# A change to a kernel

A Trainium2 kernel in raw Bass. Each change is traced through the code before it is run; then its result is given, and at the end why.

## The inputs

From the reference program:

~~~python
kernel_name = 'mk_adaln_d2_jaxref_r8_3db664'
~~~

The reference program's inputs, by name, type and shape:

~~~text
L0_attn_x: float32 [32, 256, 128]
L0_attn_Wq: float32 [128, 128]
L0_attn_Wk: float32 [32, 128]
L0_attn_Wv: float32 [32, 128]
L0_attn_Wo: float32 [128, 128]
L0_attn_E: float32 [255, 8]
L0_ffn_Wg: float32 [16, 128]
L0_ffn_W1: float32 [16, 128, 128]
L0_ffn_b1: float32 [16, 128]
L0_ffn_W2: float32 [16, 128, 128]
L0_ffn_b2: float32 [16, 128]
L0_ffn_W3: float32 [16, 128, 128]
L0_ffn_b3: float32 [16, 128]
L0_c: float32 [32, 128]
L0_wmod: float32 [128, 768]
L1_attn_W_in: float32 [512, 128]
L1_attn_conv_w: float32 [256, 1, 4]
L1_attn_conv_b: float32 [256]
L1_attn_W_x: float32 [40, 256]
L1_attn_W_dt: float32 [256, 8]
L1_attn_b_dt: float32 [256]
L1_attn_A_log: float32 [256, 16]
L1_attn_D_param: float32 [256]
L1_attn_W_out: float32 [128, 256]
L1_ffn_weight: float32 [128, 128]
L1_ffn_aux_weight1: float32 [128, 128]
L1_ffn_aux_weight2: float32 [128, 128]
L1_ffn_bias: float32 [128]
L1_c: float32 [32, 128]
L1_wmod: float32 [128, 768]
~~~

## The kernel

This version passes the check below. Parts that the changes do not touch are left out, as marked.

~~~python
from contextlib import ExitStack
import concourse.bass as bass
from concourse import mybir
F32 = mybir.dt.float32
BF16 = mybir.dt.bfloat16
I32 = mybir.dt.int32
ALU = mybir.AluOpType
ACT = mybir.ActivationFunctionType
AX_X = mybir.AxisListType.X
P = 128
B, T, D = 32, 256, 128
PAIRS = B // 2
TOK = 2 * T
TILES = TOK // P
# ... lines 15 to 25 left out
ALL_CHUNKS = CHUNKS * PAIRS
ALL_GROUPS = GROUPS * PAIRS
# ... lines 28 to 31 left out
NE, NG, TOPK, TOPG, ROUTE_SCALE = 16, 4, 4, 2, 2.5
WROWS = 32
WB = 3
BPARTS = 3
DI, NH, NS, DTR, KC = 256, 2, 16, 8, 4
DC = 16
SG = 2
BATCHES = 32
HB = 6
RING = 4
# ... lines 42 to 48 stand in the diff
    ("wo_x", (P, G * D)), ("e_shift", (QB * HD, NB * T)), ("wg_t", (P, NE)), ("w1_t", (P, NE * P)),
    ("w3_t", (P, NE * P)), ("w2_t", (P, NE * P)), ("b1_r", (1, NE * P)), ("b3_c", (P, NE)), ("b2_r", (WROWS, D)),
    ("one_of", (BPARTS, BPARTS)), ("c_t", (P, 2 * B)), ("wmod", (P, 2 * 6 * D)), ("win_t", (P, 2 * DI)),
    ("conv_w", (P, NH * KC)), ("conv_b", (P, NH)), ("wx_bc", (P, NH * 2 * NS)), ("wx_dt", (DTR, DI)),
    ("wdt_t", (DTR, DI)), ("b_dt", (P, NH)), ("a_log", (P, FETCHES * SG)), ("d_par", (P, NH)),
    ("wout_t", (P, NH * D)), ("ffn_w_t", (P, D)), ("ffn_a1", (P, D)), ("ffn_a2", (P, D)), ("ffn_b", (P, 1)),
    ("ident", (P, P)), ("mask_d", (P, G * QB)), ("sel_r", (P, P)), ("tie", (P, NG * NG)), ("sel_d", (P, 2 * 32)),
]
def build(nc, dram, out, q_rows, w_rows_d, dt_rows, bc_rows):
    ctx = ExitStack()
    with ctx:
# ... lines 60 to 63 left out
        bank = [ctx.enter_context(nc.psum_tensor(f"bank{k}", [P, 512], F32)) for k in range(8)]
# ... lines 65 to 84 left out
        ident = sb("ident", [P, P])
# ... lines 86 to 96 left out
        w_sb = ke[96:128, 1536:2048]
# ... lines 98 to 105 left out
        x_a = sb("x_a", [P, TILES, D])
# ... lines 107 to 125 left out
        w_bc = sb("w_bc", [P, WB, TOK])
        y_b = sb("y_b", [P, TOK])
        xn_s = y_b[:, :].rearrange("p (t d) -> p t d", t=TILES)
        x_b = sb("x_b", [P, 2, TILES, D])
# ... lines 130 to 159 left out
        we = sb("we", [P, TILES, WROWS])
        def ln_buffers(name, xn, s_done):
            return dict(st=sb("st_" + name, [P, TILES, 6]), mv=sb("mv_" + name, [P, TILES, 2]), sd=sb("sd_" + name, [P, TILES]),
                        rstd=sb("rstd_" + name, [P, TILES]), nw=sb("nw_" + name, [P, TILES]), xn=xn,
                        s_st=sem(name + "_st"), s_mv=sem(name + "_mv"), s_nw=sem(name + "_nw"), s_rstd=sem(name + "_rstd"),
                        s_xn=sem(name + "_xn"), s_tr=sem(name + "_tr"), s_h=s_done)
        a_h, b_h, n_h, f_h = sem("a_h"), sem("b_h"), sem("n_h"), sem("f_h")
        LN_A = ln_buffers("a", xn_a, a_h)
        LN_B = ln_buffers("b", xn_b, b_h)
        LN_S = ln_buffers("n", xn_s, n_h)
        LN_F = ln_buffers("f", xn_f, f_h)
# ... lines 171 to 177 left out
        ffn_w_t, ffn_a1, ffn_a2, ffn_m1 = (x_b[:, 0, k, :] for k in range(4))
# ... lines 179 to 184 left out
        loads = [("wq_t", flat(wq_t)), ("wk_t", flat(wk_t)), ("wv_t", flat(wv_t)), ("c_t", c_t), ("wmod", wmod),
                 ("conv_w", flat(conv_w)), ("conv_b", flat(conv_b)), ("wx_dt", wx_dt), ("wdt_t", wdt_t), ("b_dt", flat(b_dt)),
                 ("a_log", flat(neg_a)), ("d_par", flat(d_par)), ("ffn_w_t", ffn_w_t), ("ffn_a1", ffn_a1),
                 ("ffn_a2", ffn_a2), ("ffn_b", flat(ffn_b)), ("ident", flat(ident))]
# ... lines 189 to 195 left out
        with nc.Block() as block:
# ... lines 197 to 201 left out
            def _(pool):
                nc.gpsimd.memset(we[:, :, :], 0.0)
# ... lines 204 to 220 left out
            def _(act):
# ... lines 222 to 225 left out
                for k in range(NH):
                    nc.scalar.activation(w_dtx[:, k, :], bank[1 + k][:, 0:DI], ACT.Copy)
                act.wait_ge(s_m1, 1)
                nc.scalar.activation(ffn_m1, bank[3][:, 0:D], ACT.Copy).then_inc(s_m1c, 1)
                act.wait_ge(s_wc, 1)
                nc.scalar.activation(ffn_w[:, :], bank[4][:, 0:D], ACT.Copy)
            @block.vector
            def _(dve):
                nc.vector.memset(ones, 1.0)
                dve.wait_ge(loaded, LOADED)
                nc.vector.tensor_scalar(conv_b[:, :], conv_b[:, :], 0.5, None, ALU.mult)
                dve.wait_ge(s_nega, 1)
                nc.vector.tensor_scalar(neg_a[:, :], neg_a[:, :], -1.0, None, ALU.mult)
                dve.wait_ge(s_mod, 1)
                n = 0
                for m in range(12):
# ... lines 242 to 246 left out
                    else:
                        nc.vector.tensor_scalar(sgn, src, 0.0, 2.0, ALU.is_ge, ALU.mult).then_inc(s_modv, 1)
                        nc.vector.tensor_scalar(mod[:, m, :], src, -1.0, None, ALU.mult).then_inc(s_modv, 1)
# ... lines 250 to 255 left out
                        nc.vector.scalar_tensor_tensor(mod[:, m, :], sgn, -1.0, mod[:, m, :], ALU.add, ALU.mult).then_inc(s_modv, 1)
# ... lines 257 to 260 left out
        q_out = sem("q_out")
# ... lines 262 to 264 left out
        a_s, a_max, a_exp, a_t, a_tc, a_pv, a_ao, a_inv, a_dg, a_r, a_on = (
            sem("a_" + n) for n in ("s", "max", "exp", "t", "tc", "pv", "ao", "inv", "dg", "r", "on"))
        a_wo, a_y, a_back, a_res = (sem("a_" + n) for n in ("wo", "y", "back", "res"))
        m_logit, m_exp, m_ch, m_wt, m_cp, m_out = (sem("m_" + n) for n in ("logit", "exp", "ch", "wt", "cp", "out"))
        m_in = [sem(f"m_in{k}") for k in range(WB)]
        m_g, m_t, m_a, m_u, m_b, m_p, m_w2 = (sem("m_" + n) for n in ("g", "t", "a", "u", "b", "p", "w2"))
        b_y, b_back, b_x = sem("b_y"), sem("b_back"), sem("b_x")
# ... lines 272 to 279 left out
        f_o, f_y, f_bk, f_x3, f_m, f_t, f_g, f_x = (sem("f_" + n) for n in ("o", "y", "bk", "x3", "m", "t", "g", "x"))
        o_out = [sem(f"o_out{k}") for k in range(2)]
        loaded_e, b2_done = sem("loaded_e"), sem("b2_done")
        def scale_of(m, p, b):
            return mod[:, m, 2 * p + b:2 * p + b + 1]
        def half(ap, b):
            return ap[:, b * T:(b + 1) * T]
        def tile(ap, t):
            return ap[:, t * P:(t + 1) * P]
# ... lines 289 to 297 stand in the diff
        def chunk_due(lag, st):
            n, rest = divmod(st - lag, 4)
            return n if rest == 0 and 0 <= n < ALL_CHUNKS else None
        def group_due(lag, st):
            n, rest = divmod(st - lag, GROUP_STEPS)
# ... lines 303 to 309 stand in the diff
            return (p, BATCH_AT.index(rest)) if rest in BATCH_AT and 0 <= p < PAIRS else None
        def groups_valued(st):
            return max(0, min(ALL_GROUPS, (st - 1 - VALUES) // GROUP_STEPS + 1))
        def ln_stats_vector(dve, L, x, p):
            if p:
                dve.wait_ge(L["s_xn"], p)
            for t in range(TILES):
                last = nc.vector.bn_stats(L["st"][:, t, :], x[:, t, :])
            last.then_inc(L["s_st"], 1)
            dve.wait_ge(L["s_st"], p + 1)
# ... lines 320 to 327 stand in the diff
            nc.gpsimd.tensor_scalar(v, L["mv"][:, :, 1], EPS, None, ALU.add).then_inc(L["s_nw"], 1)
            pool.wait_ge(L["s_nw"], n + 1)
            nc.gpsimd.tensor_scalar(y.bitcast(I32), v.bitcast(I32), -0.5, float(ROOT_SEED), ALU.mult, ALU.add).then_inc(L["s_nw"], 1)
            n += 2
            for k in range(ROOT_STEPS):
                pool.wait_ge(L["s_nw"], n)
                nc.gpsimd.tensor_tensor(t, v, y, ALU.mult).then_inc(L["s_nw"], 1)
                pool.wait_ge(L["s_nw"], n + 1)
                nc.gpsimd.tensor_tensor(t, t, y, ALU.mult).then_inc(L["s_nw"], 1)
# ... lines 337 to 361 stand in the diff
            for t in range(TILES):
                last = nc.tensor.transpose(tile(dst, t), L["xn"][:, t, :], ident[:, :])
            last.then_inc(L["s_tr"], 1)
        def ln_out_scalar(act, L, p, shift, scale, src, h):
            act.wait_ge(L["s_tr"], p + 1)
            for b in range(2):
                last = nc.scalar.activation(half(h, b), half(src, b), ACT.Identity, bias=scale_of(shift, p, b),
# ... lines 369 to 374 left out
        def back_tensor(y, dst, done):
            for t in range(TILES):
                last = nc.tensor.transpose(tile(dst, t), tile(y, t), ident[:, :])
            last.then_inc(done, 1)
        def a_turned_tensor(pe, p, st):
            if groups_valued(st):
# ... lines 381 to 389 stand in the diff
            ln_out_scalar(act, LN_A, p, SA, CA, bank[3], h_a)
        def a_keys_tensor(pe, p):
            pe.wait_ge(a_h, p + 1)
            nc.tensor.matmul(bank[3][96:128, :], wk_t[:, :], h_a[:, :], start=True, stop=True).then_inc(a_k, 1)
        def a_keys_scalar(act, p):
            act.wait_ge(a_k, p + 1)
# ... lines 396 to 398 left out
            nc.scalar.activation(k_t[p % 2], bank[3][96:128, :], ACT.Copy).then_inc(a_kc, 1)
# ... lines 400 to 404 left out
        def a_values_in_scalar(act, p):
# ... lines 406 to 408 left out
            nc.scalar.activation(v_s[:, p % 2, :, :], bank[3][:, 0:TILES * KROWS].rearrange("p (t c) -> p t c", t=TILES),
                                 ACT.Copy).then_inc(a_vc, 1)
# ... lines 411 to 415 left out
        def a_query_scalar(act, p):
            act.wait_ge(a_q, p + 1)
            nc.scalar.activation(q_tok[:, :, :], tokens(bank[3]), ACT.Copy, scale=(1.0 / HD) ** 0.5).then_inc(a_qc, 1)
        def a_store_sync(sp, p):
# ... lines 420 to 424 left out
            sp.dma_start(q_rows.rearrange("(t q) c -> q t c", q=P), q_tok[:, :, :]).then_inc(q_out, 16)
        def a_scatter_sync(sp, p, b, k):
            sp.wait_ge(q_out, 16 * (p + 1))
# ... lines 428 to 477 left out
        def a_turn_tensor(pe, n):
# ... lines 479 to 481 left out
            for kh in range(2):
                for k in range(2):
                    last = nc.tensor.transpose(tile(bank[2], 2 * kh + k), probs[:, n % 2, k, kh * P:(kh + 1) * P], ident[:, :])
            last.then_inc(a_t, 1)
        def a_turn_scalar(act, n):
# ... lines 487 to 490 left out
            nc.scalar.activation(probs_t[:, :, i0:i0 + 2, :].rearrange("p k i c -> p k (i c)"),
                                 bank[2][:, :].rearrange("p (k c) -> p k c", k=2), ACT.Copy).then_inc(a_tc, 1)
        def a_values_tensor(pe, n):
            p, g = divmod(n, GROUPS)
            pe.wait_ge(a_tc, CPG * (n + 1))
            if n:
                pe.wait_ge(a_on, n)
            if g == 0:
# ... lines 499 to 511 stand in the diff
                    last = nc.tensor.matmul(
                        bank[3][32 * r:32 * r + 32, :].rearrange("p (i g a) -> p i g a", g=G, a=QB),
                        v_s[:, p % 2, 2 * (g // 2) + kh, :], pt[:, kh, :, :, :, r], start=(kh == 0), stop=(kh == 1))
            last.then_inc(a_pv, 1)
        def a_values_scalar(act, n):
            act.wait_ge(a_pv, n + 1)
            if n:
                act.wait_ge(a_on, n)
            nc.scalar.activation(ao_raw[:, :], bank[3][:, :], ACT.Copy).then_inc(a_ao, 1)
        def a_inverse_vector(dve, n):
# ... lines 522 to 527 left out
            nc.vector.tensor_tensor(dg[:, :, :], rinv[:, cols].unsqueeze(2).broadcast_to([P, BPG, G * QB]),
                                    mask_d[:, :].unsqueeze(1).broadcast_to([P, BPG, G * QB]), ALU.mult).then_inc(a_dg, 1)
# ... lines 530 to 534 left out
        def a_scale_vector(dve, n):
            dve.wait_ge(a_r, n + 1)
            if n >= 2 and n % 2 == 0:
                dve.wait_ge(a_wo, n // 2)
            cols = slice(BPG * (n % 2), BPG * (n % 2 + 1))
            nc.vector.tensor_tensor(ao[:, cols, :, :].rearrange("p i g a -> p (i g a)"), ao_raw[:, :], bank[3][:, :],
# ... lines 541 to 546 stand in the diff
            last.then_inc(a_wo, 1)
        def a_out_scalar(act, p, b):
            act.wait_ge(a_wo, 2 * p + b + 1)
            nc.scalar.activation(half(y_a, b), half(bank[3], b), ACT.Identity, bias=0.0, scale=scale_of(GA, p, b)).then_inc(a_y, 1)
        def a_back_tensor(pe, p):
            pe.wait_ge(a_y, 2 * p + 2)
            back_tensor(y_a, bank[3], a_back)
        def a_end_vector(dve, p):
            dve.wait_ge(a_back, p + 1)
            dve.wait_ge(xr_in, 16 * (p + 1))
            if p >= 2:
                dve.wait_ge(b_x, p - 1)
            nc.vector.tensor_tensor(x1[:, p % 2, :, :], x_res[:, :, :], tokens(bank[3]), ALU.add).then_inc(a_res, 1)
        def b_stats_vector(dve, p):
            dve.wait_ge(a_res, p + 1)
            ln_stats_vector(dve, LN_B, x1[:, p % 2, :, :], p)
        def b_turned_tensor(pe, p):
            pe.wait_ge(a_res, p + 1)
            ln_tensor(pe, LN_B, bank[3], p)
        def b_norm_scalar(act, p):
            act.wait_ge(a_back, p + 1)
            ln_norm_scalar(act, LN_B, x1[:, p % 2, :, :], p)
        def b_turned_scalar(act, p):
            if p >= 2:
                act.wait_ge(m_u, NE * (p - 1))
            ln_out_scalar(act, LN_B, p, SB, CB, bank[3], h_b[:, p % 2, :])
# ... lines 573 to 577 left out
        def m_logits_scalar(act, p):
            act.wait_ge(m_logit, p + 1)
            if p:
                act.wait_ge(m_ch, ROUTE_STEPS * p)
            nc.scalar.activation(gate[:, :, :].rearrange("p t e -> p (t e)"), bank[3][:, 0:TILES * NE], ACT.Exp,
                                 scale=-1.0).then_inc(m_exp, 1)
        def m_route_vector(dve, p, k):
# ... lines 585 to 588 left out
            if ROUTE_STEPS * p + k:
                dve.wait_ge(m_ch, ROUTE_STEPS * p + k)
# ... lines 591 to 606 left out
            elif k == 4:
                nc.vector.tensor_tensor(ties[:, :, :, :].rearrange(flat_g), ties[:, :, :, :].rearrange(flat_g),
                                        tie[:, :].unsqueeze(1).broadcast_to([P, TILES, NG * NG]), ALU.mult).then_inc(m_ch, 1)
# ... lines 610 to 615 left out
            elif k == 8:
                nc.vector.tensor_tensor(masked[:, :, :].rearrange(flat_e, g=NG), score[:, :, :].rearrange(flat_e, g=NG), open_,
                                        ALU.mult).then_inc(m_ch, 1)
# ... lines 619 to 634 left out
            elif k == 14:
                nc.vector.scalar_tensor_tensor(equal[:, :, :], prefix[:, :, :], TOPK + 0.5, equal[:, :, :], ALU.is_lt,
                                               ALU.mult).then_inc(m_ch, 1)
            elif k == 15:
                nc.vector.tensor_tensor(picked[:, :, :], picked[:, :, :], equal[:, :, :], ALU.add).then_inc(m_ch, 1)
            elif k == 16:
                nc.vector.tensor_tensor(picked[:, :, :], picked[:, :, :], score[:, :, :], ALU.mult).then_inc(m_ch, 1)
            elif k == 17:
                nc.vector.tensor_reduce(few[:, :], picked[:, :, :], AX_X, ALU.add).then_inc(m_ch, 1)
            elif k == 18:
                nc.vector.reciprocal(few[:, :], few[:, :]).then_inc(m_ch, 1)
            elif k == 19:
# ... lines 647 to 665 stand in the diff
                for k in range(WB):
                    sp.wait_ge(m_in[k], 16 * len(range(k, NE * p, WB)))
            sp.dma_start(w_rows_d, w_sb[0:NE, :]).then_inc(m_out, 16)
        def m_fetch_sync(sp, p, e):
            n = NE * p + e
            if e == 0:
                sp.wait_ge(m_out, 16 * (p + 1))
            if n >= WB:
                sp.wait_ge(m_p, n - WB + 1)
# ... lines 675 to 689 stand in the diff
            nc.tensor.matmul(bank[4][:, :], w1_t[:, e, :], h_b[:, p % 2, :], start=False, stop=True).then_inc(m_g, 1)
        def m_tanh_scalar(act, p, e):
            n = NE * p + e
            act.wait_ge(m_g, n + 1)
            if n >= 2:
                act.wait_ge(m_a, n - 1)
            nc.scalar.activation(th[:, n % 2, :], bank[4][:, :], ACT.Tanh, scale=0.5).then_inc(m_t, 1)
        def m_silu_vector(dve, p, e):
            n = NE * p + e
            dve.wait_ge(m_t, n + 1)
            if n >= 3:
                dve.wait_ge(m_w2, n - 2)
            nc.vector.scalar_tensor_tensor(zh[:, n % 3, :], th[:, n % 2, :], 1.0, bank[4][:, :], ALU.add, ALU.mult).then_inc(m_a, 1)
# ... lines 703 to 705 left out
        def m_up_vector(dve, p, e):
# ... lines 707 to 709 left out
            nc.vector.scalar_tensor_tensor(zh[:, n % 3, :], bank[4][:, :], b3_c[:, e:e + 1], zh[:, n % 3, :],
                                           ALU.add, ALU.mult).then_inc(m_b, 1)
        def m_weigh_gpsimd(pool, p, e):
            n = NE * p + e
            pool.wait_ge(m_b, n + 1)
            pool.wait_ge(m_in[n % WB], 16 * (n // WB + 1))
            nc.gpsimd.tensor_tensor(zh[:, n % 3, :], zh[:, n % 3, :], w_bc[:, n % WB, :], ALU.mult).then_inc(m_p, 1)
        def m_down_tensor(pe, p, e):
            n = NE * p + e
            pe.wait_ge(m_p, n + 1)
            nc.tensor.matmul(bank[5][:, :], w2_t[:, e, :], zh[:, n % 3, :], start=False, stop=(e == NE - 1)).then_inc(m_w2, 1)
        def m_end_scalar(act, p):
            act.wait_ge(m_w2, NE * (p + 1))
# ... lines 723 to 729 stand in the diff
            if p >= 2:
                dve.wait_ge(o_out[p % 2], 16 * (p // 2))
            nc.vector.tensor_tensor(x_b[:, p % 2, :, :], x1[:, p % 2, :, :], tokens(bank[4]), ALU.add).then_inc(b_x, 1)
        def s_stats_vector(dve, p):
            dve.wait_ge(b_x, p + 1)
            ln_stats_vector(dve, LN_S, x_b[:, p % 2, :, :], p)
        def s_norm_scalar(act, p):
            act.wait_ge(b_back, p + 1)
# ... lines 738 to 743 stand in the diff
                act.wait_ge(s_dbx, BATCHES * p)
                act.wait_ge(s_da, BATCHES * p)
            ln_out_scalar(act, LN_S, p, 6 + SA, 6 + CA, bank[4], h_s)
        def s_in_x_tensor(pe, p, h):
            pe.wait_ge(n_h, p + 1)
            if h:
# ... lines 750 to 759 left out
        def s_conv_vector(dve, p, h, back):
            a, x = (ap.rearrange("p (b t) -> p b t", b=2) for ap in (acc[:, h, :], bank[6][:, :]))
            if back == 0:
# ... lines 763 to 765 left out
                nc.vector.tensor_scalar(a, x, conv_w[:, h, KC - 1:KC], None, ALU.mult).then_inc(s_cv, 1)
            elif back < KC:
                dve.wait_ge(s_cv, KC * (2 * p + h) + back)
                nc.vector.scalar_tensor_tensor(a[:, :, back:], x[:, :, 0:T - back], conv_w[:, h, KC - 1 - back:KC - back],
                                               a[:, :, back:], ALU.mult, ALU.add).then_inc(s_cv, 1)
            else:
                dve.wait_ge(s_cv, KC * (2 * p + h + 1))
                nc.vector.tensor_scalar(act_z[:, h, :], acc[:, h, :], 0.5, conv_b[:, h:h + 1], ALU.mult, ALU.add).then_inc(s_cz, 1)
# ... lines 774 to 776 left out
        def s_silu_vector(dve, p, h):
# ... lines 778 to 781 left out
            nc.vector.scalar_tensor_tensor(x_conv[:, h, :], act_t[:, h, :], 1.0, act_z[:, h, :], ALU.add, ALU.mult).then_inc(s_xc, 1)
# ... lines 783 to 787 left out
        def s_zgate_vector(dve, p, h):
# ... lines 789 to 791 left out
            nc.vector.scalar_tensor_tensor(z_gate[:, h, :], gz_t[:, h, :], 1.0, bank[7][:, :], ALU.add, ALU.mult).then_inc(s_zg, 1)
# ... lines 793 to 811 left out
        def s_rows_scalar(act, p):
# ... lines 813 to 815 left out
            nc.scalar.activation(bc_sb, bank[6][96:128, :], ACT.Copy).then_inc(s_bcc, 1)
# ... lines 817 to 822 left out
        def s_soft_vector(dve, p, k):
# ... lines 824 to 828 left out
            elif k == 1:
                nc.vector.scalar_tensor_tensor(sp_u[:, :, :], sp_u[:, :, :], 1.0, sp_e[:, :, :], ALU.subtract,
                                               ALU.subtract).then_inc(s_spv, 1)
            elif k == 2:
                dve.wait_ge(s_spr, NH * (p + 1))
                nc.vector.tensor_tensor(sp_r[:, :, :], sp_r[:, :, :], sp_u[:, :, :], ALU.subtract).then_inc(s_spv, 1)
            else:
# ... lines 836 to 839 left out
                else:
                    dve.wait_ge(s_dt, 4 * p + 2 * h + 1)
                    nc.vector.tensor_tensor(dt_x[:, h, :], dt_s[:, h, :], x_conv[:, h, :], ALU.mult).then_inc(s_dt, 1)
# ... lines 843 to 858 left out
        def s_rows_in_sync(sp, p):
            sp.wait_ge(bc_out, 16 * (p + 1))
            for k in range(2 * SG):
                sp.dma_start(bc[:, k, :], bc_rows[8 * k:8 * k + 8, :].unsqueeze(1).broadcast_to([8, DC, TOK])).then_inc(bc_in, 16)
# ... lines 863 to 894 left out
        def s_input_gpsimd(pool, p, m):
# ... lines 896 to 903 left out
            nc.gpsimd.tensor_tensor(hb[at % HB], ring[n % RING][:, 1, :], bc[:, s, :], ALU.mult).then_inc(s_dbx, 1)
        def s_scan_vector(dve, p, m):
# ... lines 906 to 908 left out
            nc.vector.tensor_tensor_scan(hb[at % HB], bank[6][:, :], hb[at % HB], 0.0, ALU.mult, ALU.add).then_inc(s_h, 1)
        def s_read_gpsimd(pool, p, m):
            at = BATCHES * p + m
            pool.wait_ge(s_h, at + 1)
            nc.gpsimd.tensor_tensor(hb[at % HB], hb[at % HB], bc[:, SG + batch(m)[2], :], ALU.mult).then_inc(s_hc, 1)
# ... lines 914 to 925 left out
        def s_end_vector(dve, p, h):
            dve.wait_ge(s_y, BATCHES // 2 * p + BATCHES // 4 * (h + 1))
            nc.vector.scalar_tensor_tensor(z_gate[:, h, :], z_gate[:, h, :], 0.5, bank[7][:, :], ALU.mult, ALU.mult).then_inc(s_g, 1)
            dve.wait_ge(s_g, 2 * p + h + 1)
            nc.vector.scalar_tensor_tensor(z_gate[:, h, :], x_conv[:, h, :], d_par[:, h:h + 1], z_gate[:, h, :],
                                           ALU.mult, ALU.add).then_inc(s_yv, 1)
# ... lines 932 to 936 left out
        def f_out_scalar(act, p):
            act.wait_ge(f_o, p + 1)
            if p:
                act.wait_ge(f_bk, 2 * p)
            gate_scalar(bank[7], y_f, p, 6 + GA, f_y)
        def f_back_tensor(pe, p, st):
# ... lines 943 to 949 stand in the diff
            nc.vector.tensor_tensor(x_b[:, p % 2, :, :], x_b[:, p % 2, :, :], tokens(bank[3]), ALU.add).then_inc(f_x3, 1)
# ... lines 951 to 959 stand in the diff
                act.wait_ge(f_m, p)
            ln_out_scalar(act, LN_F, p, 6 + SB, 6 + CB, bank[3], h_f)
        def f_mix_tensor(pe, p):
            pe.wait_ge(f_h, p + 1)
            nc.tensor.matmul(bank[3][:, :], ffn_w[:, :], h_f[:, :], start=True, stop=True).then_inc(f_m, 1)
        def f_mix_scalar(act, p):
            act.wait_ge(f_m, p + 1)
            nc.scalar.activation(y_f[:, :], bank[3][:, :], ACT.Tanh, bias=ffn_b[:, :]).then_inc(f_t, 1)
            act.wait_ge(f_t, p + 1)
# ... lines 969 to 976 stand in the diff
            nc.vector.tensor_tensor(x_b[:, p % 2, :, :], x_b[:, p % 2, :, :], tokens(bank[3]), ALU.add).then_inc(f_x, 1)
        def f_store_sync(sp, p):
            sp.wait_ge(f_x, p + 1)
            sp.dma_start(out[p].rearrange("(t q) d -> q t d", q=P), x_b[:, p % 2, :, :]).then_inc(o_out[p % 2], 16)
        def step_sync(sp, st):
            p = due(-96, st)
            if p is not None:
                if p:
                    sp.wait_ge(a_xn, p)
                sp.dma_start(x_a[:, :, :], x_pair(p)).then_inc(xa_in, 16)
# ... lines 987 to 996 left out
            if p is not None:
                a_store_sync(sp, p)
            for b, k, at in ((0, 0, -22), (0, 1, 4), (1, 0, 37), (1, 1, 69)):
                p = due(at, st)
                if p is not None:
                    a_scatter_sync(sp, p, b, k)
            p = due(181, st)
            if p is not None:
                m_store_sync(sp, p)
            p = due(184, st)
            if p is not None:
                for e in range(WB):
                    m_fetch_sync(sp, p, e)
# ... lines 1010 to 1026 stand in the diff
            at = batch_due(1, st)
            if at is not None and at[1] % 4 >= 2:
# ... lines 1029 to 1035 stand in the diff
            n = chunk_due(0, st)
            if n is not None:
# ... lines 1038 to 1051 stand in the diff
                a_turn_tensor(pe, n)
            n = group_due(VALUES, st)
            if n is not None:
                a_values_tensor(pe, n)
            n = group_due(41, st)
            if n is not None:
                a_inverse_tensor(pe, n)
# ... lines 1059 to 1063 left out
                a_turned_tensor(pe, p, st)
            p = due(-40, st)
            if p is not None:
                a_keys_tensor(pe, p)
            p = due(-36, st)
            if p is not None:
                a_values_in_tensor(pe, p)
# ... lines 1071 to 1128 stand in the diff
                s_decay_scalar(act, *at)
            at = expert_due(1, st)
            if at is not None:
                m_tanh_scalar(act, *at)
            n = chunk_due(8, st)
            if n is not None:
                a_turn_scalar(act, n)
            n = chunk_due(2, st)
            if n is not None:
                a_exp_scalar(act, n)
# ... lines 1139 to 1144 stand in the diff
            p = due(-38, st)
            if p is not None:
                a_keys_scalar(act, p)
            p = due(-34, st)
            if p is not None:
                a_values_in_scalar(act, p)
# ... lines 1151 to 1209 stand in the diff
            at = batch_due(1, st)
            if at is not None:
                s_scan_vector(dve, *at)
            n = chunk_due(1, st)
            if n is not None:
                a_max_vector(dve, n)
            at = expert_due(4, st)
            if at is not None:
                m_up_vector(dve, *at)
            at = expert_due(2, st)
# ... lines 1220 to 1223 left out
                a_inverse_vector(dve, n)
            n = group_due(43, st)
            if n is not None:
                a_scale_vector(dve, n)
            p = due(-76, st)
            if p is not None:
                dve.wait_ge(xa_in, 16 * (p + 1))
# ... lines 1231 to 1287 stand in the diff
            at = batch_due(3, st)
            if at is not None:
                s_read_gpsimd(pool, *at)
            at = expert_due(6, st)
            if at is not None:
                m_weigh_gpsimd(pool, *at)
            at = batch_due(-3, st)
            if at is not None:
                s_input_gpsimd(pool, *at)
# ... lines 1297 to 1320 stand in the diff
            dve.wait_ge(b1_step, 1)
            nc.vector.tensor_tensor(b1_f, b1_f, b1_p, ALU.subtract).then_inc(b1_step, 1)
            dve.wait_ge(b1_step, 2)
            nc.vector.tensor_copy(b1_m, b1_f).then_inc(b1_step, 1)
            dve.wait_ge(b1_step, 3)
            nc.vector.tensor_tensor(b1_f, b1_f, b1_m, ALU.subtract).then_inc(b1_step, 1)
# ... lines 1327 to 1329 left out
            for k, part in enumerate((b1_p, b1_m, b1_l)):
                nc.vector.tensor_scalar(part, part, one_of[:, k:k + 1], None, ALU.mult).then_inc(b1_step, 1)
# ... lines 1332 to 1336 left out
        a_xn = LN_A["s_xn"]
        with nc.Block() as block:
            @block.sync
            def _(sp):
                for st in range(FIRST, LAST + 1):
# ... lines 1342 to 1349 left out
                sp.wait_ge(o_out[0], 16 * (PAIRS // 2))
                sp.wait_ge(o_out[1], 16 * (PAIRS // 2))
            @block.gpsimd
            def _(pool):
                for st in range(FIRST, LAST + 1):
                    step_gpsimd(pool, st)
            @block.tensor
            def _(pe):
                for st in range(FIRST, LAST + 1):
# ... lines 1359 to 1365 left out
            def _(act):
                for st in range(FIRST, LAST + 1):
                    step_scalar(act, st)
            @block.vector
            def _(dve):
                for st in range(FIRST, LAST + 1):
                    if st == 0:
                        dve.wait_ge(loaded_e, 16 * EARLY)
                    if st == 160:
                        dve.wait_ge(loaded_late, 16 * (len(late_loads) - EARLY))
                        nc.vector.tensor_scalar(b2_r, b2_r, 2.0, None, ALU.mult).then_inc(b2_done, 1)
                    step_vector(dve, st)
def kernel(**inputs):
# ... lines 1379 to 1395 left out
    b2 = np.zeros((WROWS, D), one)
# ... lines 1397 to 1405 left out
    arrays = {
# ... lines 1407 to 1417 left out
        "ffn_a2": f["L1_ffn_aux_weight2"], "ffn_b": f["L1_ffn_bias"][:, None], "ident": np.eye(P, dtype=one),
# ... lines 1419 to 1426 left out
    out = nc.dram_tensor("out", (PAIRS, TOK, D), F32, kind="ExternalOutput").ap()
# ... lines 1428 to 1434 left out
~~~

## The check

Each version is built for the chip and then run in the instruction-level simulator with its race detector on. The run must end, and the outputs must be finite and agree with the reference within bounds. A version can fail by a data race, a semaphore race, a deadlock, NaN or inf, wrong values, a read of memory that it has not written, or a refusal by the build. The simulator fills memory that was never written with NaN and refuses most reads of bytes that still belong to an earlier tile. The race detector takes semaphore waits and drains, with what follows from them, as order. Queue order serves between TensorE's matmuls and transposes, except in the row-tile case below; on another engine it does not order a compute instruction's write after an earlier compute instruction's read, whatever the distance. It also counts as data races, when nothing orders them, two engines on one PSUM bank and 32-partition quadrant, reads included; two matmuls from different row tiles of one tiling mode into one bank and quadrant; and two Pool instructions in which different Q7 cores both read or both write the same 16 partitions, the cores being counted from each operand's start partition. A wait on an engine's compute instruction covers its earlier compute instructions. Most reads of SBUF or PSUM bytes last written under another tensor's name are refused, padding included.

## Change 1, to the kernel above

~~~diff
--- before.py
+++ after.py
@@ -42,7 +42,7 @@
 FETCHES = DI // DC
 ROOT_SEED = 0x5F3759DF
 ROOT_STEPS = 3
-ROOT_MARKS = 1 + 4 * ROOT_STEPS
+ROOT_MARKS = 3 + 4 * ROOT_STEPS
 SA, CA, GA, SB, CB, GB = range(6)
 IN_SHAPES = [
     ("x", (PAIRS, TOK, D)), ("wq_t", (P, P)), ("wk_t", (P, KROWS)), ("wv_t", (P, KROWS)),
@@ -289,9 +289,10 @@
         def tokens(ap):
             return ap.rearrange("p (t d) -> p t d", t=TILES)
         STEPS = 4 * CHUNKS
-        EXPERT, SCAN, ROUTE_STEPS = 192, 352, 21
+        ROUTE_STEPS, ROUTE, EXPERT, EVERY = 21, 164, 192, 8
+        IN_X, SCAN, END, TURNED_S = 345, 384, 482, 3
         GROUP_STEPS, VALUES = 4 * CPG, 37
-        FIRST, LAST = -100, STEPS * (PAIRS - 1) + 510
+        FIRST, LAST = -100, STEPS * (PAIRS - 1) + 534
         def due(at, st):
             p, rest = divmod(st - at, STEPS)
             return p if rest == 0 and 0 <= p < PAIRS else None
@@ -303,7 +304,7 @@
             return n if rest == 0 and 0 <= n < ALL_GROUPS else None
         def expert_due(lag, st):
             p, rest = divmod(st - EXPERT - lag, STEPS)
-            return (p, rest // 6) if rest % 6 == 0 and rest // 6 < NE and 0 <= p < PAIRS else None
+            return (p, rest // EVERY) if rest % EVERY == 0 and 0 <= p < PAIRS else None
         BATCH_AT = [21 * m // 8 for m in range(BATCHES)]
         def batch_due(lag, st):
             p, rest = divmod(st - SCAN - lag, STEPS)
@@ -320,8 +321,8 @@
             for t in range(TILES):
                 last = nc.vector.bn_aggr(L["mv"][:, t, :], L["st"][:, t, :])
             last.then_inc(L["s_mv"], 1)
-        def ln_root_gpsimd(pool, L, p, offset=False):
-            v, y, t, n = L["sd"][:, :], L["rstd"][:, :], L["nw"][:, :], (ROOT_MARKS + 2 * offset) * p
+        def ln_root_gpsimd(pool, L, p):
+            v, y, t, n = L["sd"][:, :], L["rstd"][:, :], L["nw"][:, :], ROOT_MARKS * p
             pool.wait_ge(L["s_mv"], p + 1)
             if p:
                 pool.wait_ge(L["s_xn"], p)
@@ -337,25 +338,17 @@
                 pool.wait_ge(L["s_nw"], n + 2)
                 nc.gpsimd.tensor_scalar(t, t, -0.5, 1.5, ALU.mult, ALU.add).then_inc(L["s_nw"], 1)
                 pool.wait_ge(L["s_nw"], n + 3)
-                last = k == ROOT_STEPS - 1 and not offset
-                nc.gpsimd.tensor_tensor(y, y, t, ALU.mult).then_inc(L["s_rstd"] if last else L["s_nw"], 1)
+                nc.gpsimd.tensor_tensor(y, y, t, ALU.mult).then_inc(L["s_nw"], 1)
                 n += 4
-            if offset:
-                pool.wait_ge(L["s_nw"], n)
-                nc.gpsimd.tensor_tensor(t, y, L["mv"][:, :, 0], ALU.mult).then_inc(L["s_nw"], 1)
-                pool.wait_ge(L["s_nw"], n + 1)
-                nc.gpsimd.tensor_scalar(t, t, -1.0, None, ALU.mult).then_inc(L["s_rstd"], 1)
+            pool.wait_ge(L["s_nw"], n)
+            nc.gpsimd.tensor_tensor(t, y, L["mv"][:, :, 0], ALU.mult).then_inc(L["s_nw"], 1)
+            pool.wait_ge(L["s_nw"], n + 1)
+            nc.gpsimd.tensor_scalar(t, t, -1.0, None, ALU.mult).then_inc(L["s_rstd"], 1)
         def ln_norm_scalar(act, L, x, p):
             act.wait_ge(L["s_rstd"], p + 1)
             for t in range(TILES):
                 last = nc.scalar.activation(L["xn"][:, t, :], x[:, t, :], ACT.Identity, bias=L["nw"][:, t:t + 1],
                                             scale=L["rstd"][:, t:t + 1])
-            last.then_inc(L["s_xn"], 1)
-        def ln_norm_gpsimd(pool, L, x, p):
-            pool.wait_ge(L["s_rstd"], p + 1)
-            for t in range(TILES):
-                last = nc.gpsimd.tensor_scalar(L["xn"][:, t, :], x[:, t, :], L["mv"][:, t, 0:1], L["rstd"][:, t:t + 1],
-                                               ALU.subtract, ALU.mult)
             last.then_inc(L["s_xn"], 1)
         def ln_tensor(pe, L, dst, p):
             pe.wait_ge(L["s_xn"], p + 1)
@@ -381,9 +374,11 @@
                 pe.wait_ge(a_on, groups_valued(st))
             if p:
                 pe.wait_ge(a_y, 2 * p - 1)
-            if p >= 4:
-                pe.wait_ge(f_x3, p - 3)
             ln_tensor(pe, LN_A, bank[3], p)
+        def a_norm_scalar(act, p):
+            if p:
+                act.wait_ge(q_out, 16 * p)
+            ln_norm_scalar(act, LN_A, x_a, p)
         def a_turned_scalar(act, p):
             if p:
                 act.wait_ge(a_q, p)
@@ -499,13 +494,13 @@
                 pe.wait_ge(a_vc, p + 1)
                 if p:
                     pe.wait_ge(m_exp, p)
+            if g == 1 and p:
+                pe.wait_ge(m_cp, p)
             if g == 2:
                 pe.wait_ge(a_qc, min(p + 2, PAIRS))
                 pe.wait_ge(a_y, 2 * p + 1)
-                if p >= 3:
-                    pe.wait_ge(f_x3, p - 2)
             if g == 3 and p >= 3:
-                pe.wait_ge(f_x, p - 2)
+                pe.wait_ge(f_t, p - 2)
             pt = probs_t[:, :, :, :].rearrange("p k i (a g r) -> p k i g a r", g=G, r=H // G)
             for kh in range(2):
                 for r in range(H // G):
@@ -541,6 +536,8 @@
                                     ALU.mult).then_inc(a_on, 1)
         def a_out_tensor(pe, p, b):
             pe.wait_ge(a_on, GROUPS * p + 2 * (b + 1))
+            if b and p >= 2:
+                pe.wait_ge(f_x, p - 1)
             for g in range(G):
                 last = nc.tensor.matmul(half(bank[3], b).rearrange("p (i a) -> p i a", a=QB), wo_x[:, g, :], ao[:, :, g, :],
                                         start=(g == 0), stop=(g == G - 1))
@@ -647,19 +644,19 @@
                 nc.vector.tensor_scalar(few[:, :], few[:, :], 0.5 * ROUTE_SCALE, None, ALU.mult).then_inc(m_ch, 1)
             else:
                 nc.vector.tensor_tensor(we[:, :, 0:NE], picked[:, :, :], few_e, ALU.mult).then_inc(m_ch, 1)
-        def m_weights_tensor(pe, p):
+        def m_weights_tensor(pe, p, st):
             pe.wait_ge(m_ch, ROUTE_STEPS * (p + 1))
-            if p:
-                pe.wait_ge(b_y, p)
+            if groups_valued(st):
+                pe.wait_ge(a_on, groups_valued(st))
             for t in range(TILES):
-                last = nc.tensor.transpose(tile(bank[5], t)[0:WROWS, :], we[:, t, :], ident[:, :])
+                last = nc.tensor.transpose(tile(bank[3], t)[0:WROWS, :], we[:, t, :], ident[:, :])
             last.then_inc(m_wt, 1)
         def m_weights_scalar(act, p):
             act.wait_ge(m_wt, p + 1)
             if p:
                 act.wait_ge(m_w2, NE * p)
                 act.wait_ge(m_out, 16 * p)
-            nc.scalar.activation(w_sb, bank[5][0:WROWS, :], ACT.Copy).then_inc(m_cp, 1)
+            nc.scalar.activation(w_sb, bank[3][0:WROWS, :], ACT.Copy).then_inc(m_cp, 1)
         def m_store_sync(sp, p):
             sp.wait_ge(m_cp, p + 1)
             if p:
@@ -675,15 +672,19 @@
             sp.dma_start(w_bc[:, n % WB, :], w_rows_d[e:e + 1, :].broadcast_to([P, TOK])).then_inc(m_in[n % WB], 16)
         def m_bias_tensor(pe, p):
             pe.wait_ge(m_cp, p + 1)
-            if p == 0:
+            if p:
+                pe.wait_ge(b_y, p)
+            else:
                 pe.wait_ge(b2_done, 1)
             nc.tensor.matmul(bank[5][:, :], b2_r, w_sb, start=True, stop=False)
         def m_gate_tensor(pe, p, e):
             n = NE * p + e
             if e == 0:
                 pe.wait_ge(b_h, p + 1)
-                if p:
-                    pe.wait_ge(n_h, p)
+            if e == 1 and p:
+                pe.wait_ge(b_x, p)
+            if e == TURNED_S and p:
+                pe.wait_ge(n_h, p)
             if n:
                 pe.wait_ge(m_b, n)
             nc.tensor.matmul(bank[4][:, :], b1_p[:, e * P:(e + 1) * P], ones, start=True, stop=False)
@@ -723,7 +724,7 @@
             gate_scalar(bank[5], y_b, p, GB, b_y)
         def m_back_tensor(pe, p):
             pe.wait_ge(b_y, p + 1)
-            pe.wait_ge(m_b, NE * (p + 1))
+            pe.wait_ge(m_b, min(NE * (p + 1) + 1, NE * PAIRS))
             back_tensor(y_b, bank[4], b_back)
         def m_end_vector(dve, p):
             dve.wait_ge(b_back, p + 1)
@@ -738,6 +739,7 @@
             ln_norm_scalar(act, LN_S, x_b[:, p % 2, :, :], p)
         def s_turned_tensor(pe, p):
             pe.wait_ge(b_x, p + 1)
+            pe.wait_ge(m_b, min(NE * (p + 1) + TURNED_S, NE * PAIRS))
             ln_tensor(pe, LN_S, bank[4], p)
         def s_turned_scalar(act, p):
             if p:
@@ -943,7 +945,6 @@
             pe.wait_ge(f_y, p + 1)
             if groups_valued(st):
                 pe.wait_ge(a_on, groups_valued(st))
-            pe.wait_ge(a_y, min(2 * (p + 3) + 1, 2 * PAIRS))
             back_tensor(y_f, bank[3], f_bk)
         def f_res_vector(dve, p):
             dve.wait_ge(f_bk, 2 * p + 1)
@@ -951,9 +952,11 @@
         def f_stats_vector(dve, p):
             dve.wait_ge(f_x3, p + 1)
             ln_stats_vector(dve, LN_F, x_b[:, p % 2, :, :], p)
-        def f_turned_tensor(pe, p, st):
-            if groups_valued(st):
-                pe.wait_ge(a_on, groups_valued(st))
+        def f_norm_scalar(act, p):
+            act.wait_ge(f_bk, 2 * p + 1)
+            ln_norm_scalar(act, LN_F, x_b[:, p % 2, :, :], p)
+        def f_turned_tensor(pe, p):
+            pe.wait_ge(f_x3, p + 1)
             ln_tensor(pe, LN_F, bank[3], p)
         def f_turned_scalar(act, p):
             if p:
@@ -969,8 +972,10 @@
             for b in range(2):
                 last = nc.scalar.activation(half(y_f, b), half(y_f, b), ACT.Identity, bias=0.0, scale=scale_of(6 + GB, p, b))
             last.then_inc(f_g, 1)
-        def f_end_tensor(pe, p):
+        def f_end_tensor(pe, p, st):
             pe.wait_ge(f_g, p + 1)
+            if groups_valued(st):
+                pe.wait_ge(a_on, groups_valued(st))
             back_tensor(y_f, bank[3], f_bk)
         def f_end_vector(dve, p):
             dve.wait_ge(f_bk, 2 * p + 2)
@@ -1010,17 +1015,17 @@
             at = expert_due(8, st)
             if at is not None and at[1] + WB < NE:
                 m_fetch_sync(sp, at[0], at[1] + WB)
-            p = due(332, st)
+            p = due(IN_X + 21, st)
             if p is not None:
                 s_rows_sync(sp, p)
+            p = due(IN_X + 23, st)
+            if p is not None:
+                s_rows_in_sync(sp, p)
             for h in range(NH):
-                p = due(336 + 2 * h, st)
+                p = due(IN_X + 25 + 2 * h, st)
                 if p is not None:
                     s_store_sync(sp, p, h)
-            p = due(339, st)
-            if p is not None:
-                s_rows_in_sync(sp, p)
-            p = due(340, st)
+            p = due(IN_X + 28, st)
             if p is not None:
                 for n in range(RING):
                     s_fetch_sync(sp, p, n)
@@ -1029,7 +1034,7 @@
                 n = batch(at[1])[0] + RING
                 if n < FETCHES:
                     s_fetch_sync(sp, at[0], n)
-            p = due(506, st)
+            p = due(END + 44, st)
             if p is not None:
                 f_store_sync(sp, p)
         def step_tensor(pe, st):
@@ -1038,14 +1043,14 @@
                 a_scores_tensor(pe, n)
             at = expert_due(0, st)
             if at is not None:
-                if at[1] == 0:
-                    m_bias_tensor(pe, at[0])
                 m_gate_tensor(pe, *at)
             at = expert_due(3, st)
             if at is not None:
                 m_up_tensor(pe, *at)
             at = expert_due(9, st)
             if at is not None:
+                if at[1] == 0:
+                    m_bias_tensor(pe, at[0])
                 m_down_tensor(pe, *at)
             n = chunk_due(7, st)
             if n is not None:
@@ -1071,58 +1076,58 @@
             p = due(-32, st)
             if p is not None:
                 a_query_tensor(pe, p)
-            for b, at in ((0, 76), (1, 140)):
+            p = due(524, st)
+            if p is not None:
+                f_end_tensor(pe, p, st)
+            for b, at in ((0, 76), (1, 142)):
                 p = due(at, st)
                 if p is not None:
                     a_out_tensor(pe, p, b)
-            p = due(144, st)
+            p = due(146, st)
             if p is not None:
                 a_back_tensor(pe, p)
-            p = due(156, st)
+            p = due(157, st)
             if p is not None:
                 b_turned_tensor(pe, p)
-            p = due(160, st)
+            p = due(161, st)
             if p is not None:
                 m_logits_tensor(pe, p)
             p = due(178, st)
             if p is not None:
-                m_weights_tensor(pe, p)
-            p = due(295, st)
+                m_weights_tensor(pe, p, st)
+            p = due(EXPERT + 16 * EVERY + 5, st)
             if p is not None:
                 m_back_tensor(pe, p)
-            p = due(307, st)
+            p = due(EXPERT + 18 * EVERY + 5, st)
             if p is not None:
                 s_turned_tensor(pe, p)
             for h in range(NH):
-                p = due(311 + 5 * h, st)
+                p = due(IN_X + 5 * h, st)
                 if p is not None:
                     s_in_x_tensor(pe, p, h)
             for h in range(NH):
-                p = due(324 + 2 * h, st)
+                p = due(IN_X + 13 + 2 * h, st)
                 if p is not None:
                     s_step_tensor(pe, p, h)
-            p = due(329, st)
+            p = due(IN_X + 18, st)
             if p is not None:
                 s_rows_tensor(pe, p)
             for h in range(NH):
-                p = due(331 + 5 * h, st)
+                p = due(IN_X + 20 + 5 * h, st)
                 if p is not None:
                     s_in_z_tensor(pe, p, h)
-            p = due(448, st)
+            p = due(END, st)
             if p is not None:
                 f_out_tensor(pe, p)
-            p = due(464, st)
+            p = due(492, st)
             if p is not None:
                 f_back_tensor(pe, p, st)
-            p = due(492, st)
-            if p is not None:
-                f_turned_tensor(pe, p, st)
-            p = due(496, st)
+            p = due(508, st)
+            if p is not None:
+                f_turned_tensor(pe, p)
+            p = due(511, st)
             if p is not None:
                 f_mix_tensor(pe, p)
-            p = due(501, st)
-            if p is not None:
-                f_end_tensor(pe, p)
         def step_scalar(act, st):
             at = batch_due(0, st)
             if at is not None:
@@ -1139,6 +1144,9 @@
             n = group_due(39, st)
             if n is not None:
                 a_values_scalar(act, n)
+            p = due(-68, st)
+            if p is not None:
+                a_norm_scalar(act, p)
             p = due(-42, st)
             if p is not None:
                 a_turned_scalar(act, p)
@@ -1151,59 +1159,62 @@
             p = due(-30, st)
             if p is not None:
                 a_query_scalar(act, p)
-            for b, at in ((0, 78), (1, 142)):
+            for b, at in ((0, 78), (1, 144)):
                 p = due(at, st)
                 if p is not None:
                     a_out_scalar(act, p, b)
-            p = due(153, st)
+            p = due(155, st)
             if p is not None:
                 b_norm_scalar(act, p)
-            p = due(157, st)
+            p = due(159, st)
             if p is not None:
                 b_turned_scalar(act, p)
-            p = due(162, st)
+            p = due(163, st)
             if p is not None:
                 m_logits_scalar(act, p)
-            p = due(179, st)
+            p = due(180, st)
             if p is not None:
                 m_weights_scalar(act, p)
-            p = due(293, st)
+            p = due(EXPERT + 16 * EVERY + 3, st)
             if p is not None:
                 m_end_scalar(act, p)
-            p = due(304, st)
+            p = due(EXPERT + 18 * EVERY + 1, st)
             if p is not None:
                 s_norm_scalar(act, p)
-            p = due(309, st)
+            p = due(EXPERT + 18 * EVERY + 6, st)
             if p is not None:
                 s_turned_scalar(act, p)
             for h in range(NH):
-                p = due(316 + 5 * h, st)
+                p = due(IN_X + 5 + 5 * h, st)
                 if p is not None:
                     s_conv_scalar(act, p, h)
             for h in range(NH):
-                p = due(326 + h, st)
+                p = due(IN_X + 15 + h, st)
                 if p is not None:
                     s_step_scalar(act, p, h)
-            p = due(328, st)
+            p = due(IN_X + 17, st)
             if p is not None:
                 s_exp_scalar(act, p)
-            p = due(330, st)
+            p = due(IN_X + 19, st)
             if p is not None:
                 s_log_scalar(act, p)
-            p = due(331, st)
+            p = due(IN_X + 20, st)
             if p is not None:
                 s_rows_scalar(act, p)
             for h in range(NH):
-                p = due(333 + 5 * h, st)
+                p = due(IN_X + 22 + 5 * h, st)
                 if p is not None:
                     s_z_scalar(act, p, h)
-            p = due(449, st)
+            p = due(END + 1, st)
             if p is not None:
                 f_out_scalar(act, p)
-            p = due(494, st)
+            p = due(509, st)
             if p is not None:
                 f_turned_scalar(act, p)
-            p = due(498, st)
+            p = due(502, st)
+            if p is not None:
+                f_norm_scalar(act, p)
+            p = due(512, st)
             if p is not None:
                 f_mix_scalar(act, p)
         def step_vector(dve, st):
@@ -1231,57 +1242,57 @@
                 ln_stats_vector(dve, LN_A, x_a, p)
                 if p == 0:
                     b1_parts_vector(dve)
-            p = due(146, st)
+            p = due(148, st)
             if p is not None:
                 a_end_vector(dve, p)
-            p = due(147, st)
+            p = due(149, st)
             if p is not None:
                 b_stats_vector(dve, p)
             for k in range(ROUTE_STEPS):
-                p = due(164 + k // 2, st)
+                p = due(ROUTE + k // 2, st)
                 if p is not None:
                     m_route_vector(dve, p, k)
-            p = due(297, st)
+            p = due(EXPERT + 16 * EVERY + 6, st)
             if p is not None:
                 m_end_vector(dve, p)
-            p = due(298, st)
+            p = due(EXPERT + 16 * EVERY + 7, st)
             if p is not None:
                 s_stats_vector(dve, p)
             for h in range(NH):
                 for k in range(KC + 1):
-                    p = due(312 + 5 * h + k, st)
+                    p = due(IN_X + 1 + 5 * h + k, st)
                     if p is not None:
                         s_conv_vector(dve, p, h, k)
             for h in range(NH):
-                p = due(318 + 5 * h, st)
+                p = due(IN_X + 7 + 5 * h, st)
                 if p is not None:
                     s_silu_vector(dve, p, h)
             for h in range(NH):
-                p = due(327 + h, st)
+                p = due(IN_X + 16 + h, st)
                 if p is not None:
                     s_relu_vector(dve, p, h)
             for k in range(7):
-                p = due(330 + k, st)
+                p = due(IN_X + 19 + k, st)
                 if p is not None:
                     s_soft_vector(dve, p, k)
-            p = due(333, st)
+            p = due(IN_X + 22, st)
             if p is not None:
                 s_zero_vector(dve, p)
             for h in range(NH):
-                p = due(335 + 5 * h, st)
+                p = due(IN_X + 24 + 5 * h, st)
                 if p is not None:
                     s_zgate_vector(dve, p, h)
-            for h, at in ((0, 403), (1, 446)):
+            for h, at in ((0, SCAN + 51), (1, SCAN + 94)):
                 p = due(at, st)
                 if p is not None:
                     s_end_vector(dve, p, h)
-            p = due(466, st)
+            p = due(494, st)
             if p is not None:
                 f_res_vector(dve, p)
-            p = due(467, st)
+            p = due(495, st)
             if p is not None:
                 f_stats_vector(dve, p)
-            p = due(503, st)
+            p = due(526, st)
             if p is not None:
                 f_end_vector(dve, p)
         def step_gpsimd(pool, st):
@@ -1297,24 +1308,15 @@
             p = due(-74, st)
             if p is not None:
                 ln_root_gpsimd(pool, LN_A, p)
-            p = due(-70, st)
-            if p is not None:
-                if p:
-                    pool.wait_ge(q_out, 16 * p)
-                ln_norm_gpsimd(pool, LN_A, x_a, p)
-            p = due(149, st)
-            if p is not None:
-                ln_root_gpsimd(pool, LN_B, p, offset=True)
-            p = due(300, st)
-            if p is not None:
-                ln_root_gpsimd(pool, LN_S, p, offset=True)
-            p = due(469, st)
+            p = due(151, st)
+            if p is not None:
+                ln_root_gpsimd(pool, LN_B, p)
+            p = due(EXPERT + 16 * EVERY + 9, st)
+            if p is not None:
+                ln_root_gpsimd(pool, LN_S, p)
+            p = due(497, st)
             if p is not None:
                 ln_root_gpsimd(pool, LN_F, p)
-            p = due(473, st)
-            if p is not None:
-                pool.wait_ge(f_bk, 2 * p + 1)
-                ln_norm_gpsimd(pool, LN_F, x_b[:, p % 2, :, :], p)
         def b1_parts_vector(dve):
             dve.wait_ge(b1_in, 32)
             nc.vector.tensor_copy(b1_p, b1_f).then_inc(b1_step, 1)
~~~

### Trace

1. The diff, hunk by hunk.
- ROOT_MARKS goes from 13 to 15, the stride of `s_nw`.
- Constants: EVERY 8, IN_X 345, SCAN 384, END 482, TURNED_S 3, LAST +534.
- `expert_due` uses EVERY and drops its `< NE` bound.
- `ln_root_gpsimd` always forms the offset in `nw`. `ln_norm_gpsimd` is removed.
- A-turn (bank 3) loses its `f_x3` wait. `a_norm_scalar` is new (`q_out`, xn_a).
- `a_values_tensor` (bank 3): `m_cp` at g 1, no `f_x3` at g 2, `f_t` instead of `f_x` at g 3.
- `a_out_tensor` (bank 3): new `f_x` wait for b = 1.
- Router weights move from bank 5 to bank 3. `m_bias_tensor` gets `b_y`.
- Bank 4 handover: `b_x`, `n_h` and `m_b` waits are placed by expert.
- `f_back_tensor` loses its `a_y` wait. `f_norm_scalar` is new. `f_turned_tensor` waits on `f_x3`, and `f_end_tensor` waits on `a_on`.
- The step tables of all five engines are retimed.

2. Root marks. For one p, `s_nw` gets 2 increments at the start, 4 in each of 3 rounds, and 1 from `tensor_tensor(t, y, L["mv"][:, :, 0], ALU.mult)`, which makes 15. The final negation increments `s_rstd`. So p = 0 starts at 0, p = 1 at 15 and p = 15 at 225. The constant `3 + 4 * ROOT_STEPS` = 15 agrees. After the rounds n = 14, and the last wait is on 15, the value then present.

3. Can Pool overwrite `nw` while Scalar still reads it for p-1? `pool.wait_ge(L["s_xn"], p)` precedes the writes, and `s_xn` now comes from the last Scalar norm. That closes it for LN_A and LN_F.

4. Period length. CHUNKS is in lines left out, so STEPS needs a bound. `expert_due` now returns `rest // EVERY` for any rest below STEPS. Index e must stay below 16 for `w1_t`, with NE = 16, so STEPS is at most 128. The fixed value 4 for `g` (cases 0 to 3, `2 * (g // 2) + kh` into four tiles) and `a_out_tensor` for b = 0 at 76, after group 1's scale at GROUP_STEPS + 43, fit GROUP_STEPS = 32 and STEPS = 128. The steps below use 128; a smaller value would only move later pairs earlier.

5. Bank 3 between the weights and group 1. `m_weights_tensor(p)` is issued at 128p + 178 and its Scalar copy at 128p + 180. Group 1 of pair p + 1 comes at 128(p+1) + 69 = 128p + 197. For that pair the wait reads `m_cp` ≥ p + 1, which is the copy of pair p. Before the weights, `groups_valued(178)` = 140 // 32 + 1 = 5 covers group 4, issued at 165. For pair 15 no group 1 follows. The next PE user is `f_back_tensor(13)` at 2156, whose `f_y` wait covers the Scalar copy issued at 2100. This handover is ordered.

6. Bank 3 for the feed-forward. `f_back_tensor(p)` at 492 is read by Vector at 494, and `f_turned_tensor` waits `f_x3` p + 1. `f_mix_tensor` waits `f_h`, and its output is read at 512. Group 3 of pair q is at 128q + 133. The mix of pair q-3 is at 128q + 128, and `pe.wait_ge(f_t, p - 2)` names exactly that mix. For q = 3 it is `f_t` ≥ 1, mix of pair 0 at 512, before 517. Good.

7. The end transposes and the out projection. `f_end_tensor(p)` is at 524 + 128p, and Vector reads at 526 + 128p with `.then_inc(f_x, 1)`. `a_out_tensor(q, 1)` is at 128q + 142. The end transpose before it is that of pair q-3, at 128q + 140, which brings `f_x` to q-2. Which value does the new line ask for? It reads `if b and p >= 2: pe.wait_ge(f_x, p - 1)`. That is q-1, one more than the preceding end phase gives.

8. By hand.
- q = 0, 1: no wait.
- q = 2: PE at step 2·128 + 142 = 398 waits `f_x` ≥ 1.
- The only increments of `f_x` are in `f_end_vector`. The first, pair 0, sits at Vector step 526 and first waits `f_bk` ≥ 2.
- `f_bk` comes from `back_tensor(y_f, bank[3], f_bk)` on PE: the first at step 492 (`f_back_tensor(0, st)`), the second at step 524 (`f_end_tensor(0, st)`).

Both lie behind step 398 in the PE program.

9. Might an earlier PE instruction satisfy it, or might the wait be skipped? The wait is on the `pe` queue, and the loop `for st in range(FIRST, LAST + 1)` issues in step order, so nothing at 492 or 524 is issued until it passes. The hint of a shorter period does not help: with STEPS ≤ 128 step 398 only moves earlier. For it to be later than 524, STEPS would have to be more than 191, which step 4 excludes. The cycle is PE wait → `f_x` → Vector `f_bk` wait → later PE transposes. It holds on every schedule.

10. Is any fault met before PE step 398? Bank 4 first. `m_back_tensor(0)` at 325 waits `m_b` ≥ 17. Expert 0 of pair 1 has its gate at 320, up at 323 and `m_up_vector` at 324, all before. At 328 expert 1 waits `b_x` ≥ 1, from Vector step 326, whose source `b_back` is PE 325. `s_turned_tensor(0)` at 341 waits `m_b` ≥ 19. Experts 1 and 2 gate at 328 and 336, up at 339 and Vector 340, so 19 is reached. Expert 3, at 344, waits `n_h` ≥ 1, from Scalar at 342. No cycle and no overlap there.

11. Bank 5. `m_bias_tensor(1)` now comes at 329 and waits `b_y` ≥ 1, whose increment in Scalar step 323 follows `m_w2` ≥ 16 from PE step 192 + 9 + 120 = 321. `m_weights_scalar(1)` at 308 waits `m_w2` ≥ 16, reached only at 321. Scalar then stalls at 308. PE needs Scalar's tanh of pair 0's experts 14 and 15 (steps 305 and 313) to reach 321, and expert 15's tanh stands behind 308 on Scalar.

12. That last finding needs the index checked. `m_weights_scalar(p)` is at 180 + 128p, so for p = 1 it is 308, and `act.wait_ge(m_w2, NE * p)` stands unchanged. Expert 15 of pair 0 has its tanh at 192 + 1 + 120 = 313. Its `m_down_tensor` waits `m_p` 16, after `m_b` 16, after `m_up_vector` and `m_a`, after `m_t` 16, so `m_w2` 16 cannot precede Scalar step 313. In the old table the last tanh was at 192 + 1 + 90 = 283 and the down matmul at 291, both before 307. Here is a second, earlier cycle: Scalar 308 → `m_w2` 16 → Pool → Vector → `m_t` 16 → Scalar 313. It too is certain, again a hang.

13. Weighing. Both cycles hold on every schedule. The Scalar one at step 308 is met first, and the PE one at 398 stands behind it. Data orders checked up to there are closed by semaphores. The forecast is that the run stops with engines waiting on each other.

Verdict before the run: it deadlocks (chance of passing: 3 in 100).

### Result

The version deadlocked.

~~~text
DeadlockException: Deadlock detected!
simulate(): machine quiescent with 9 timeline(s) still parked — deadlock:
  Core 0: ACT waits for PE, PE waits for DVE, DVE waits for ACT.
  Core 0: ACT is stuck at I-19573 (EventSemaphore, just before kernel.py:659): m_w2 (Sem193) is 15 and must be >= 16. PE I-9879 (Matmult, kernel.py:721) would add 1, but comes 20 instructions after I-9852, where PE is stuck; 240 more instructions would add to it.
  Core 0: PE is stuck at I-9852 (Matmult, kernel.py:706): m_a (Sem189) is 15 and must be >= 16. DVE I-26614 (TensorScalarPtr, kernel.py:703) would add 1, but comes 1 instruction after I-26613, where DVE is stuck; 240 more instructions would add to it.
  Core 0: DVE is stuck at I-26613 (EventSemaphore, just before kernel.py:703): m_t (Sem188) is 15 and must be >= 16. ACT I-19583 (Activation, kernel.py:697) would add 1, but comes 7 instructions after I-19573, where ACT is stuck; 240 more instructions would add to it.
  Core 0: PL is stuck at I-3534 (EventSemaphore, just before kernel.py:717): m_b (Sem191) is 15 and must be >= 16. DVE I-26617 (TensorScalarPtr, kernel.py:711) would add 1, but comes 3 instructions after I-26613, where DVE is stuck; 240 more instructions would add to it.
  Core 0: SP is stuck at I-478 (EventSemaphore, just before kernel.py:665): m_cp (Sem182) is 1 and must be >= 2. ACT I-19574 (Activation, kernel.py:659) would add 1, but comes 1 instruction after I-19573, where ACT is stuck; 14 more instructions would add to it.
~~~

## Trying a fix

Step 12's cycle: ACT holds at `m_w2` 15 of 16, with the tanh for `m_t` 16 behind it. It need only cover the `w_sb` read in `m_bias_tensor(p-1)`, so `NE * (p - 1) + 1` suffices. Steps 7 to 9's `f_x` wait needs `p - 2`.

~~~diff
--- before.py
+++ after.py
@@ -537,6 +537,6 @@
         def a_out_tensor(pe, p, b):
             pe.wait_ge(a_on, GROUPS * p + 2 * (b + 1))
-            if b and p >= 2:
-                pe.wait_ge(f_x, p - 1)
+            if b and p >= 3:
+                pe.wait_ge(f_x, p - 2)
             for g in range(G):
                 last = nc.tensor.matmul(half(bank[3], b).rearrange("p (i a) -> p i a", a=QB), wo_x[:, g, :], ao[:, :, g, :],
@@ -655,5 +655,5 @@
             act.wait_ge(m_wt, p + 1)
             if p:
-                act.wait_ge(m_w2, NE * p)
+                act.wait_ge(m_w2, NE * (p - 1) + 1)
                 act.wait_ge(m_out, 16 * p)
             nc.scalar.activation(w_sb, bank[3][0:WROWS, :], ACT.Copy).then_inc(m_cp, 1)
~~~

The bias matmul of pair p-1 precedes that pair's first down matmul on PE, so the lower count still protects `w_sb`, and it arrives long before Scalar step 308. `f_x` at q-2 names the end transposes of pair q-3, the last before the projection. The main risk lies in the retimed scan phase and the aliases in left-out lines; the `m_p` wait for the early weight fetches now holds SP for about six steps, which the ring likely absorbs. Chance of passing: 82 in 100.

The patched version passed the check.

The run confirms that both waits can be met and that the order they leave satisfies the detector; the patched version was not run on a chip. The patch cures both cycles, keeps the whole change, and adds no order. Neither hunk was tested alone. A wait across steps remains: SP at step 312 waits for `m_p` 16, due from Pool step 318. The forecast that this wait and the retimed scan phase do no harm leaned on left-out lines. The pass shows that the wait is met, not that the ring absorbs it.

## Why change 1 failed

A queue cannot pass a wait whose increment needs a later instruction on that queue. The rule comes from the code and the message. Before the change the experts came every 6 steps, which put the last tanh at 283 and the last down matmul at 291, both ahead of Scalar step 307. A chip would hang too; the Trainium skill's page "Debugging Trainium Hangs" names unsatisfiable semaphore waits as a cause. The second wait falls under the same rule.

The trace in hindsight. The forecast was right, by the reported cause. Steps 11 and 12 decided it, and they hold.

Step 4 inferred STEPS = 128 because CHUNKS is left out, and later step numbers rest on that.

The second fault, in steps 7 to 9, lay behind the first, and no run showed it. Recounted, it holds: the PE wait at step 398 needs a count that follows PE step 524. The patched version first asks at step 526, after it.

To carry over. When a pipeline phase is stretched or moved, recompute for each unchanged wait whether the increment it asks for needs, directly or through other queues, any instruction behind the wait on its own queue; if it does, the run hangs. Do the same for the count in each newly placed wait.
